# A change to a kernel

A Trainium2 kernel in raw Bass. Each change is traced through the code before it is run; then its result is given, and at the end why.

## The inputs

From the reference program:

~~~python
kernel_name = 'mk_prb_d1_jaxref_r4_6372e9'
_drawn_inputs = setup_inputs
def setup_inputs(seed: int=0):
    np.random.seed(seed)
    _w = jnp.asarray
    def _L0_attn_setup():
        import jax, jax.numpy as jnp
        import numpy as np
        EMBED_DIM = 256
        NUM_HEADS = 16
        HEAD_DIM = EMBED_DIM // NUM_HEADS
        NUM_FEATS = 64
        YAT_EPS = 0.1
        BATCH = 4
        SEQ = 1024
        def _spherical_features(x, projection):
            x_norm = x / (jnp.linalg.norm(x, axis=-1, keepdims=True) + 1e-08)
            proj = jnp.einsum('bhsd,hfd->bhsf', x_norm, projection)
            return jax.nn.relu(proj) + YAT_EPS
        key = jax.random.key(seed)
        ks = jax.random.split(key, 6)
        s = 1.0 / np.sqrt(EMBED_DIM)
        return {'x': jax.random.normal(ks[0], (BATCH, SEQ, EMBED_DIM), jnp.float32), 'Wq': jax.random.normal(ks[1], (EMBED_DIM, EMBED_DIM), jnp.float32) * s, 'bq': jnp.zeros((EMBED_DIM,), jnp.float32), 'Wk': jax.random.normal(ks[2], (EMBED_DIM, EMBED_DIM), jnp.float32) * s, 'bk': jnp.zeros((EMBED_DIM,), jnp.float32), 'Wv': jax.random.normal(ks[3], (EMBED_DIM, EMBED_DIM), jnp.float32) * s, 'bv': jnp.zeros((EMBED_DIM,), jnp.float32), 'Wo': jax.random.normal(ks[4], (EMBED_DIM, EMBED_DIM), jnp.float32) * s, 'bo': jnp.zeros((EMBED_DIM,), jnp.float32), 'projection': jax.random.normal(ks[5], (NUM_HEADS, NUM_FEATS, HEAD_DIM), jnp.float32)}
    _L0_attn_in = _L0_attn_setup()
    def _L0_ffn_setup():
        import jax, jax.numpy as jnp
        import numpy as np
        NUM_EXPERTS = 8
        TOP_K = 2
        CAP_RATIO = 1.25
        INIT_STD = 0.02
        key = jax.random.key(seed)
        k1, k2, k3, k4 = jax.random.split(key, 4)
        B, T, H, F = (4, 512, 256, 1024)
        x = jax.random.normal(k1, (B, T, H), jnp.float32)
        router_w = jax.random.normal(k2, (NUM_EXPERTS, H), jnp.float32) * INIT_STD
        w1 = jax.random.normal(k3, (NUM_EXPERTS, H, F), jnp.float32) * INIT_STD
        w2 = jax.random.normal(k4, (NUM_EXPERTS, F, H), jnp.float32) * INIT_STD
        return {'x': x, 'router_w': router_w, 'w1': w1, 'w2': w2}
    _L0_ffn_in = _L0_ffn_setup()
    _d = {'L0_attn_x': _L0_attn_in['x'], 'L0_attn_Wq': _L0_attn_in['Wq'], 'L0_attn_bq': _L0_attn_in['bq'], 'L0_attn_Wk': _L0_attn_in['Wk'], 'L0_attn_bk': _L0_attn_in['bk'], 'L0_attn_Wv': _L0_attn_in['Wv'], 'L0_attn_bv': _L0_attn_in['bv'], 'L0_attn_Wo': _L0_attn_in['Wo'], 'L0_attn_bo': _L0_attn_in['bo'], 'L0_attn_projection': _L0_attn_in['projection'], 'L0_ffn_router_w': _L0_ffn_in['router_w'], 'L0_ffn_w1': _L0_ffn_in['w1'], 'L0_ffn_w2': _L0_ffn_in['w2']}
    _x0 = _d['L0_attn_x']
    _d['L0_attn_x'] = jax.random.normal(jax.random.fold_in(jax.random.key(seed), 1), (8, 1024, 256), dtype=_x0.dtype)
    del _x0
    return _d
def setup_inputs(seed=0):
    import zlib
    import numpy as np
    out = dict(_drawn_inputs(seed))
    spreads = {'L0_attn_bq': (0.0, 0.8),
     'L0_attn_bk': (0.0, 0.8),
     'L0_attn_bv': (0.0, 0.1),
     'L0_attn_bo': (0.0, 0.1)}
    factors = {'L0_attn_Wq': 5.889, 'L0_attn_Wk': 5.289, 'L0_attn_Wv': 2.89, 'L0_attn_projection': 8.0}
    for name, (base, spread) in spreads.items():
        noise = np.random.default_rng([zlib.crc32(name.encode()), seed]).standard_normal(out[name].shape)
        drawn = base * np.exp(spread * noise) if base else spread * noise
        out[name] = jnp.asarray(drawn.astype(out[name].dtype))
    for name, factor in factors.items():
        out[name] = (out[name] * factor).astype(out[name].dtype)
    return out
~~~

## The kernel

This version passes the check below. Parts that the changes do not touch are left out, as marked.

~~~python
from contextlib import ExitStack
import concourse.bass as bass
from concourse import mybir
P = 128
B, S, D = 8, 1024, 256
H, HD, F = 16, 16, 64
E, TOPK, FF = 8, 2, 1024
N = B * S
CAP = int(1.25 * N * TOPK / E) + 1
NT = S // P
HT = NT // 2
HS = HT * P
KC = D // P
PAIRS = H // 2
KVW = 2 * (HD + 1)
WCOLS = 3 * D + E
TS = 256
MT = (N * TOPK + E * (TS - 1)) // TS
RROWS = -(-CAP // TS) * TS
TRASH = E * RROWS
DUMP = TRASH + TS
# ... lines 22 to 27 stand in the diff
assert LASTG >= 5 and NG > 2
W_SCALE = 16.0
R_SCALE = 256.0
H_SCALE = 64.0
P_SCALE = 1.0 / 16.0
EPSF = 0.1 * P_SCALE
MAGIC = 1597463007.0
F32, F16, I32, U32 = mybir.dt.float32, mybir.dt.float16, mybir.dt.int32, mybir.dt.uint32
# ... lines 36 to 40 left out
def prep(*names):
    return [("prep", n) for n in names]
# ... lines 43 to 50 stand in the diff
NTH = {use: n + 1 for part in (PREP, TAIL) for n, use in enumerate(part)}
RANK_AT = {"body": 3, "tail": 1}
SMALL_BANKS = 3
BIG_BANKS = 4
ACT_READS = {"xT0", "xT1", "xT2", "xT3", "oT0", "oT1", "oT2", "oT3", "nrm0", "nrm1", "vsum", "cn"} | {f"v{t}" for t in range(NT)}
# ... lines 56 to 68 left out
class Chain:
    def __init__(self, sem, per):
        self.sem, self.per = sem, per
    def start(self, eng, b):
        self.eng, self.base, self.n = eng, b * self.per, 0
    def step(self, ins):
        self.n += 1
        ins.then_inc(self.sem, 1)
    def wait(self):
        self.eng.wait_ge(self.sem, self.base + self.n)
    def link(self, ins):
        self.step(ins)
        self.wait()
    def end(self):
        assert self.n == self.per, (self.n, self.per)
def moe_attention(nc, x, Wq, bq, Wk, bk, Wv, bv, Wo, bo, proj_t, router_t, w1, w2, out):
    xrows = x.rearrange("b s d -> (b s) d")
    orows = out.rearrange("b s d -> (b s) d")
    xs = nc.dram_tensor("xn_split", [N + P, 2 * D], F16, kind="Internal").ap()
    meta = nc.dram_tensor("slot_table", [META_ROWS, 2], I32, kind="Internal").ap()
    wsplit = nc.dram_tensor("experts_split", [E, P, 4, 2, 1024], F16, kind="Internal").ap()
    with ExitStack() as ctx:
# ... lines 91 to 121 left out
        area = sb("area", [P, AREA // 4], F32)
        cursor = [EXPERT // 2]
        def view(shape, dt):
            n = 1
            for k in shape:
                n *= k
            words = n * (2 if dt == F16 else 4) // 4
            a = area[:, cursor[0]:cursor[0] + words]
            cursor[0] += words
            assert cursor[0] * 4 <= AREA, cursor[0] * 4
            if dt != F32:
                a = a.bitcast(dt)
            names = "abcd"[:len(shape)]
# ... lines 135 to 141 stand in the diff
        q_hl = [view([KC, 2, HS], F16) for _ in range(2)]
        k_hl = [view([KC, 2, HS], F16) for _ in range(2)]
        sq = view([2, KC, HS], F32)
# ... lines 145 to 151 stand in the diff
        rq = view([PAIRS, 2, HS], F16)
        kvt = view([256], F32)
        cs_b = view([H, HD + 1], F32)
        kvf = view([PAIRS, KVW], F32)
        kv_hl = view([2, PAIRS, KVW], F16)
        cn_b = view([H, HD + 1], F32)
        nT = view([HS], F32)
        nsq = view([HT, 4, 8], F32)
        ny = view([HT, 4, 8], F32)
# ... lines 161 to 171 stand in the diff
        mv = view([NT, 2], F32)
        va = view([NT], F32)
        vy = view([NT], F32)
# ... lines 175 to 182 stand in the diff
        mi = view([NT, 8], U32)
        ix = view([2, NT], F32)
        oh = view([2, NT, E], F32)
        m16 = view([NT + 1, E], F16)
# ... lines 187 to 193 left out
        gate = view([2, NT], F32)
# ... lines 195 to 201 stand in the diff
        raw_p = stage[:, KC * (WCOLS + D):KC * (WCOLS + D + 512)].rearrange("p (m n) -> p m n", m=KC)
        clear = rk_near[:, 0].rearrange("p a b -> p (a b)").bitcast(I32)[:, 0:2 * DUMP // P]
        zero_rows = rk_near[:, 1].rearrange("p a b -> p (a b)").bitcast(F16)[:, 0:2 * D]
# ... lines 205 to 219 left out
        norm_guess = sem("norm_guess")
        pool_norm = sem("pool_norm")
        norm_ready = sem("norm_ready")
# ... lines 223 to 226 left out
        x_loaded = [sem(f"x_loaded{i}") for i in range(2)]
# ... lines 228 to 230 left out
        resid_ready = sem("resid_ready")
        xn_ready = sem("xn_ready")
        xs_stored = [sem(f"xs_stored{i}") for i in range(2)]
        prep_filled, attn_filled = sem("prep_filled"), sem("attn_filled")
        prep_read, attn_read = sem("prep_read"), sem("attn_read")
# ... lines 236 to 244 left out
        feat_filled = sem("feat_filled")
        feat_relu = sem("feat_relu")
# ... lines 247 to 256 left out
        o_ready, o_high = sem("o_ready"), sem("o_high")
        o_split = sem("o_split")
# ... lines 259 to 262 left out
        dve_prep, dve_attn, dve_table = sem("dve_prep"), sem("dve_attn"), sem("dve_table")
# ... lines 264 to 274 left out
        def small_ap(phase, part, name, b, eng=None):
# ... lines 276 to 280 left out
        def nth(part, name, b):
# ... lines 282 to 287 stand in the diff
            return ap[bass.ds(first, count), :]
        def hold(eng, s, value):
            eng.wait_ge(s, value)
# ... lines 291 to 293 left out
        def w_load(sp, e, c):
            if c < 2:
                src = w1_rows[bass.ds(e * D + c * P, P), :]
                dst = w_raw[c % 2]
            else:
                src = w2_rows[bass.ds(e * FF + (c - 2) * 4 * P, 4 * P), :].rearrange("(c p) d -> p c d", p=P)
                dst = w_raw[c % 2].rearrange("p (c d) -> p c d", c=4)
            if c >= 2:
                hold(sp, w_lo, e * 4 + c - 1)
            sp.dma_start(dst, src).then_inc(w_in[c % 2], 16)
        def w_store(sp, e, c):
            dst = ws_rows[bass.ds(e * P, P), c, :]
# ... lines 306 to 314 stand in the diff
            sp.dma_start(dst, xhl[half].rearrange("p t h n -> p t (h n)")).then_inc(xs_stored[half], 16)
        def out_store(sp, b, k):
            dst = orows[bass.ds(b * S + k * 2 * P, 2 * P), :].rearrange("(t p) d -> p t d", p=P)
            wait_read(sp, "attn", f"out{k}", b, hold)
# ... lines 319 to 324 stand in the diff
            w_load(sp, b, 2)
            if body:
# ... lines 327 to 343 stand in the diff
        def rows_turn(sp, t):
# ... lines 345 to 348 left out
                sp.dma_start_transpose(moe_xT[t % XT][:, :, a * P:(a + 1) * P], xg[:, t % XR, a, :]).then_inc(rows_turned[t % XT], 16)
# ... lines 350 to 357 stand in the diff
            sp.dma_start(raw_o, Wo.rearrange("(k p) n -> p k n", p=P)).then_inc(weights_loaded, 16)
            sp.dma_start(bv_col[:, :], bv.rearrange("(k p) -> p k", p=P), allow_slow_non_contiguous=True).then_inc(weights_loaded, 16)
            sp.dma_start(bo_row, bo.rearrange("(a n) -> a n", a=1)).then_inc(weights_loaded, 16)
# ... lines 361 to 365 left out
            for l in range(H // KC):
                sp.dma_start(raw_p[l * HD:(l + 1) * HD, :, l * F:(l + 1) * F], per_head[l]).then_inc(proj_loaded, 16)
            sp.wait_ge(slots_cleared, 1)
            sp.dma_start(meta[0:DUMP, :].rearrange("(p a) c -> p (a c)", p=P), clear[:, 0:2 * DUMP // P]).then_inc(table_cleared, 16)
# ... lines 370 to 377 stand in the diff
                for side in range(2):
                    sp.dma_start(bo_two[hl:hl + 1, side * D:(side + 1) * D], bo_hl[0:1, hl, :]).then_inc(bias_placed, 16)
            sp_turn(sp, 0, "body")
            for b in range(1, B - 2):
# ... lines 382 to 385 left out
            for e in range(E):
                if e == 1:
# ... lines 388 to 390 left out
                    wait_read(sp, "attn", "out3", B - 1)
                    for n in range(2):
                        sp.wait_ge(out_stored[n], 16 * 2 * B)
                    sp.wait_ge(meta_stored, 16 * TOPK * NT * B)
# ... lines 395 to 404 left out
        def w_high(act, e, c, first=False):
# ... lines 406 to 411 left out
        def qk_read_half(act, b, half, n0=0, n1=4):
            for n in range(n0, n1):
                side, m = n // 2, n % 2
                act.wait_ge(qk_filled, b * QK_USES + half * 4 + n + 1)
                nc.scalar.activation(sq[:, side, m, :], big[n][:, :], ACT.Square,
                                     bias=bqk_w[:, side, m:m + 1]).then_inc(qk_squared, 1)
                nc.scalar.activation((q_hl, k_hl)[side][half][:, m, 0, :], big[n][:, :], ACT.Identity,
                                     bias=bqk_w[:, side, m:m + 1]).then_inc(qk_high, 1)
# ... lines 420 to 427 left out
        def q_relu(act, b, half):
            for p_ in range(PAIRS):
                n = 2 * NT + half * PAIRS + p_
                act.wait_ge(feat_filled, b * FEAT_USES + n + 1)
                nc.scalar.activation(rq[:, p_, 0, :], big[n % BIG_BANKS][:, :], ACT.Relu).then_inc(feat_relu, 1)
        def take(act, phase, part, name, b):
            act.wait_ge(filled[part], nth(part, name, b))
            return small_ap(phase, part, name, b)
        def xn_high(act, b, half, first=False):
# ... lines 437 to 439 left out
            nc.scalar.copy(xhl[half][:, :, 0, :], xn).then_inc(xn_split, 1)
        def xT_copy(act, phase, b, half):
            for j in range(2):
                src = f16(take(act, phase, "prep", f"xT{2 * half + j}", b)).rearrange("p (t c q) -> p c t q", t=2, c=4)
                dst = xT[half].rearrange("p c (t q) -> p c t q", q=P)[:, :, 2 * j:2 * j + 2, :]
                nc.scalar.copy(dst, src).then_inc(prep_taken, 1)
        def v_copy(act, phase, b, t):
            nc.scalar.copy(v32[:, t, :], take(act, phase, "prep", f"v{t}", b)[:, 0:D + E]).then_inc(prep_taken, 1)
        def squares_copy(act, phase, b, half):
# ... lines 449 to 470 stand in the diff
                nc.scalar.copy(oT[:, 2 * j:2 * j + 2], src).then_inc(attn_taken, 1)
        def act_turn(act, b, phase, first=False):
# ... lines 473 to 477 left out
            nc.scalar.activation(eg, dl, ACT.Exp, scale=1.0 / R_SCALE).then_inc(gate_exp, 1)
# ... lines 479 to 488 left out
            nc.scalar.copy(cn_b.rearrange("p h d -> p (h d)"), take(act, phase, "attn", "cn", b)[:, 0:H * (HD + 1)]) \
                .then_inc(attn_taken, 1)
            if body:
                xn_high(act, b + 1, 1)
# ... lines 493 to 524 stand in the diff
                act.wait_ge(mh_filled, t * 4 + j + 1)
                if not first:
                    act.wait_ge(mh_split, t * 4 + j - 3)
                nc.scalar.activation(h32[j].rearrange("p a b -> p (a b)"), big[j][:, :], ACT.Silu,
                                     scale=1.0 / R_SCALE).then_inc(mh_silu, 1)
# ... lines 530 to 538 left out
        def _(act):
# ... lines 540 to 550 left out
            v_copy(act, "first", 0, 2)
            v_copy(act, "first", 0, 3)
            qk_read_half(act, 0, 1)
# ... lines 554 to 559 stand in the diff
            act_turn(act, B - 1, "tail")
            wait_read(act, "attn", "out3", B - 1)
            for n in range(2):
                act.wait_ge(out_stored[n], 16 * 2 * B)
# ... lines 564 to 574 left out
        def qk_project(pe, b, half, first):
            for n in range(4):
                t = half * 4 + n
                side, m = n // 2, n % 2
                if half == 1:
                    pe.wait_ge(qk_split, b * QK_USES + n + 1)
                elif not first:
                    pe.wait_ge(qf_split, (b - 1) * QF_USES + 12 + n + 1)
                if n == 0:
                    wait_read(pe, "prep", f"xT{2 * half + 1}", b)
                for i, (wl, xl) in enumerate(PASSES):
                    for k in range(KC):
                        c0 = side * D + m * P
                        mm = nc.tensor.matmul(big[n][:, :], w_hl[:, wl, k, c0:c0 + P], xT[half][:, xl * KC + k, :],
                                              start=(i == 0 and k == 0), stop=(i == 2 and k == KC - 1))
                mm.then_inc(qk_filled, 1)
# ... lines 591 to 690 left out
        def o_transpose(pe, phase, b, half):
            for j in range(2):
                dst = f16(small_ap(phase, "attn", f"oT{2 * half + j}", b, pe)).rearrange("p (t c q) -> p t c q", t=2, c=4)
                if j == 0:
                    pe.wait_ge(o_split, b * 2 + half + 1)
                for tl in range(2):
                    for hl in range(2):
                        for m in range(KC):
                            mm = nc.tensor.transpose(dst[:, tl, hl * KC + m, :],
                                                     o_hl[:, 2 * j + tl, hl, m * P:(m + 1) * P], ident16[:, :])
                mm.then_inc(attn_filled, 1)
# ... lines 702 to 724 left out
        def pe_turn(pe, b, phase):
# ... lines 726 to 744 left out
            mm.then_inc(attn_filled, 1)
# ... lines 746 to 750 left out
            nc.tensor.matmul(dst[:, 0:PAIRS * KVW], cfeat[:, :], kvf.rearrange("p a c -> p (a c)"),
                             start=True, stop=True).then_inc(attn_filled, 1)
# ... lines 753 to 755 left out
            attend(pe, phase, b, HT - 1)
# ... lines 757 to 771 stand in the diff
            else:
                o_project(pe, phase, b, 1)
        def v_and_squares(pe, phase, b, half, attended=None):
# ... lines 775 to 819 left out
        def _(pe):
# ... lines 821 to 847 left out
        def w_low(pool, e, c):
            hold(pool, w_hi, e * 4 + c + 1)
            nc.gpsimd.tensor_tensor(w_st[c % 2][:, 1, :], w_raw[c % 2], w_st[c % 2][:, 0, :], ALU.subtract).then_inc(w_lo, 1)
        def x_low(pool, b, half):
            hold(pool, xn_split, b * 2 + half + 1)
            nc.gpsimd.tensor_tensor(xhl[half][:, :, 1, :], xn, xhl[half][:, :, 0, :], ALU.subtract).then_inc(xl_split, 1)
        def v_total(pool, b):
            wait_read(pool, "prep", "v7", b, hold)
            nc.gpsimd.tensor_tensor(vtmp, v32[:, 0:4, 0:D], v32[:, 4:8, 0:D], ALU.add).then_inc(pool_prep, 1)
            hold(pool, pool_prep, b * 2 + 1)
            nc.gpsimd.tensor_tensor(vtmp[:, 0:2, :], vtmp[:, 0:2, :], vtmp[:, 2:4, :], ALU.add).then_inc(pool_prep, 1)
            hold(pool, pool_prep, b * 2 + 2)
            nc.gpsimd.tensor_tensor(vsum[:, :, 0:HD], vtmp[:, 0, :].rearrange("p (h d) -> p h d", h=H),
# ... lines 861 to 867 stand in the diff
                if apart:
# ... lines 869 to 875 stand in the diff
                link(g.tensor_scalar(nu, nu, -0.5, 1.5, ALU.mult, ALU.add))
# ... lines 877 to 885 stand in the diff
        def pool_turn(pool, b, phase):
# ... lines 887 to 891 left out
            if not body:
                scatter(pool, b)
                w_low(pool, b, 2)
                w_low(pool, b, 3)
# ... lines 896 to 905 stand in the diff
        @block.gpsimd
        def _(pool):
            g = nc.gpsimd
            ch = Chain(pool_first, 20)
# ... lines 910 to 912 left out
            ch.wait()
# ... lines 914 to 922 left out
            ch.wait()
# ... lines 924 to 933 left out
            ch.step(g.iota(tok_i, pattern=[[P, NT]], base=0, channel_multiplier=1))
            ch.step(g.iota(dump_i, pattern=[[1, TOPK], [P * TOPK, NT]], base=DUMP, channel_multiplier=TOPK))
            ch.step(g.memset(vp, 0.0))
            ch.link(g.memset(kvf, 0.0))
# ... lines 938 to 945 stand in the diff
            for b in range(1, B - 1):
                pool_turn(pool, b, "body")
            pool_turn(pool, B - 1, "tail")
            pool.wait_ge(tab_ready, 1)
            pool.wait_ge(kv_tile_done, B * NT)
            pool.wait_ge(meta_stored, 16 * TOPK * NT * B)
            pool.wait_ge(zero_stored, 16)
            for n in range(2):
                pool.wait_ge(xs_stored[n], 16 * B)
            last_row = pool.to_reg(N - 1)
            def meta_load(t, u):
                row = pool.value_load(tab[0:1, 1, bass.ds(t, 1)], min_val=0, max_val=TRASH)
                src = meta[bass.ds(row, TS), :].rearrange("(a p) c -> p a c", p=P)
                pool.dma_start(mt[:, u % GRP, :, :], src).then_inc(meta_in, 16)
# ... lines 960 to 997 left out
        def rsqrt_guess(ch, y, a, u, ready=None):
            ch.link(v.tensor_scalar(u.bitcast(I32), a.bitcast(I32), 1, None, ALU.arith_shift_right))
            ins = v.tensor_scalar(y.bitcast(I32), u.bitcast(I32), -1.0, MAGIC, ALU.mult, ALU.add)
            if ready is None:
                ch.link(ins)
            else:
                ins.then_inc(ready, 1)
        def rsqrt(ch, y, a, u):
            rsqrt_guess(ch, y, a, u)
            for _ in range(3):
# ... lines 1008 to 1025 stand in the diff
        def normalise_rows(dve, b, half, first=False):
            if not (first and half == 0):
# ... lines 1028 to 1034 stand in the diff
            ins.then_inc(xn_ready, 1)
        def drain(dve, phase, part, name, b):
            dve.wait_ge(filled[part], nth(part, name, b))
            return small_ap(phase, part, name, b)
        def qk_halves(dve, b, half, n0=0, n1=4):
            for n in range(n0, n1):
                side, m = n // 2, n % 2
                dst = (q_hl, k_hl)[side][half]
                dve.wait_ge(qk_high, b * QK_USES + half * 4 + n + 1)
                v.scalar_tensor_tensor(dst[:, m, 1, :], big[n][:, :], bqk_w[:, side, m:m + 1], dst[:, m, 0, :],
                                       ALU.add, ALU.subtract).then_inc(qk_split, 1)
        def norms(dve, phase, b, half):
# ... lines 1047 to 1059 stand in the diff
                            rnf.broadcast_to([P, HT, H, HD]), ALU.mult).then_inc(vp_ready, 1)
        def choose(dve, b):
            wait_read(dve, "prep", "v7", b, hold)
# ... lines 1063 to 1065 left out
            cha.wait()
            v.tensor_tensor(dl, mx[:, :, 1], mx[:, :, 0], ALU.subtract).then_inc(gate_in, 1)
            for t in range(NT):
                cha.step(v.max_index(mi[:, t, :], mx[:, t, :], lg[:, t, :]))
            cha.wait()
# ... lines 1071 to 1074 left out
            v.tensor_tensor(m16[:, 0:NT, :], oh[:, 0], oh[:, 1], ALU.add).then_inc(masks_ready, 1)
        def place_read(dve, phase, b):
            src = drain(dve, phase, "attn", "rank", b)
# ... lines 1078 to 1081 left out
        def place(dve, b, first):
            cha.link(v.tensor_tensor(rsel, oh, rank.unsqueeze(1).broadcast_to([P, TOPK, NT, E]), ALU.mult))
            cha.link(v.tensor_reduce(rpos, rsel, AX.X, ALU.add))
            cha.step(v.tensor_scalar(keep, rpos, float(CAP), None, ALU.is_lt))
            cha.link(v.scalar_tensor_tensor(slot, ix, float(RROWS), rpos, ALU.mult, ALU.add))
            cha.link(v.tensor_tensor(slot, slot, dump_f[:, :, :], ALU.subtract))
            cha.link(v.tensor_tensor(slot, slot, keep, ALU.mult))
            cha.link(v.tensor_tensor(slot, slot, dump_f[:, :, :], ALU.add))
            dve.wait_ge(gate_exp, b + 1)
            cha.link(v.tensor_scalar(gate[:, 1, :], eg, 1.0, None, ALU.add))
            cha.link(v.reciprocal(gate[:, 0, :], gate[:, 1, :]))
            cha.link(v.tensor_scalar(gate[:, 0, :], gate[:, 0, :], 1.0 / (H_SCALE * R_SCALE), None, ALU.mult))
            cha.link(v.tensor_tensor(gate[:, 1, :], gate[:, 0, :], eg, ALU.mult))
            if not first:
                dve.wait_ge(meta_stored, b * 16 * TOPK * NT)
            cha.step(v.tensor_copy(rec[:, :, :, 0], tok_f[:, :].unsqueeze(1).broadcast_to([P, TOPK, NT])))
            cha.step(v.tensor_copy(rec[:, :, :, 1].bitcast(F32), gate))
            cha.link(v.tensor_copy(slot_i, slot))
            cha.step(v.tensor_scalar(tok_f[:, :], tok_f[:, :], float(S), None, ALU.add))
            v.tensor_scalar(dump_f[:, :, :], dump_f[:, :, :], float(S * TOPK), None, ALU.add).then_inc(slots_ready, 1)
        def kv_build(dve, phase, b):
            src = drain(dve, phase, "attn", "kvT", b)[:, 0:256].rearrange("p (a c) -> p a c", c=32)
            wait_read(dve, "attn", "vsum", b)
# ... lines 1105 to 1107 left out
            v.tensor_tensor(kvf[rows_[1], :, HD + 1:], src[rows_[1], :, 0:HD + 1], csv[rows_[1], :, 1, :], ALU.add) \
                .then_inc(attn_read, 1)
            wait_read(dve, "attn", "kvT", b)
            v.tensor_copy(kv_hl[:, 0], kvf).then_inc(kvf_ready, 1)
            dve.wait_ge(kvf_ready, b + 1)
            v.tensor_tensor(kv_hl[:, 1], kvf, kv_hl[:, 0], ALU.subtract).then_inc(kv_split, 1)
        def q_low(dve, b, half, p0, p1):
            for p_ in range(p0, p1):
                n = 2 * NT + half * PAIRS + p_
                dve.wait_ge(feat_relu, b * FEAT_USES + n + 1)
# ... lines 1118 to 1147 stand in the diff
                src = drain(dve, phase, "attn", f"out{k}", b)[:, :].rearrange("p (t d) -> p t d", t=2)
                if half == 1:
                    dve.wait_ge(out_stored[k % 2], b * 32 + 16)
# ... lines 1151 to 1173 stand in the diff
            dve.wait_ge(kv_tile_done, (b + 1) * NT)
            v.tensor_copy(kvt, kvbank[:, 0:256]).then_inc(kvt_copied, 1)
            q_low(dve, b, 0, 0, 4)
            kv_build(dve, phase, b)
            q_low(dve, b, 0, 4, PAIRS)
            if body:
                normalise_rows(dve, b + 1, 1)
# ... lines 1181 to 1212 stand in the diff
            ch.start(dve, 0)
# ... lines 1214 to 1226 left out
            dve.wait_ge(vsum_ready, B)
            dve.wait_ge(vp_ready, 2 * B)
# ... lines 1229 to 1248 left out
        def hidden_split(dve, t, u):
            for j in range(4):
                dve.wait_ge(mh_silu, t * 4 + j + 1)
                v.tensor_scalar(hT[u % 2][:, 2 * j:2 * j + 2, 0, :], h32[j], H_SCALE, None, ALU.mult).then_inc(mh_step, 1)
                dve.wait_ge(mh_step, t * 4 + j + 1)
                v.scalar_tensor_tensor(hT[u % 2][:, 2 * j:2 * j + 2, 1, :], h32[j], H_SCALE, hT[u % 2][:, 2 * j:2 * j + 2, 0, :],
                                       ALU.mult, ALU.subtract).then_inc(mh_split, 1)
        @block.vector
        def _(dve):
            ch = Chain(dve_first, 0)
            ch.start(dve, 0)
            v.memset(raw_p, 0.0).then_inc(proj_zeroed, 1)
# ... lines 1261 to 1268 stand in the diff
            ch.step(v.tensor_scalar(bo_row, bo_row, W_SCALE, None, ALU.mult))
            ch.link(v.tensor_scalar(bv_hl[:, 0, :], bv_col[:, :], W_SCALE, None, ALU.mult))
            ch.step(v.scalar_tensor_tensor(bv_hl[:, 1, :], bv_col[:, :], W_SCALE, bv_hl[:, 0, :], ALU.mult, ALU.subtract))
            columns = (slice(0, 3 * D), W_SCALE), (slice(3 * D, WCOLS), R_SCALE)
            for c, scale in columns:
                ch.link(v.tensor_scalar(w_hl[:, 0, :, c], raw_w[:, :, c], scale, None, ALU.mult))
            for n, (c, scale) in enumerate(columns):
                ins = v.scalar_tensor_tensor(w_hl[:, 1, :, c], raw_w[:, :, c], scale, w_hl[:, 0, :, c], ALU.mult, ALU.subtract)
                if n == 0:
                    ch.step(ins)
            ins.then_inc(w_ready, 1)
# ... lines 1280 to 1284 left out
            dve.wait_ge(proj_loaded, 16 * H // KC)
# ... lines 1286 to 1288 left out
            ch.wait()
            dve.wait_ge(table_cleared, 16)
            dve.wait_ge(zero_stored, 16)
            for n, (dst, src, scale) in enumerate(scaled):
                ins = v.scalar_tensor_tensor(dst[:, 1], src, scale, dst[:, 0], ALU.mult, ALU.subtract)
# ... lines 1294 to 1305 stand in the diff
            v.tensor_tensor(bo_hl[0:1, 1, :], bo_row, bo_hl[0:1, 0, :], ALU.subtract).then_inc(bias_split, 1)
            dve_turn(dve, 0, "body", first=True)
            for b in range(1, B - 1):
                dve_turn(dve, b, "body")
            dve_turn(dve, B - 1, "tail")
            wait_read(dve, "attn", "out3", B - 1)
# ... lines 1312 to 1315 left out
            for n in range(2):
                dve.wait_ge(out_stored[n], 16 * 2 * B)
# ... lines 1318 to 1343 left out
~~~

## The check

Each version is built for the chip and then run in the instruction-level simulator with its race detector on. The run must end, and the outputs must be finite and agree with the reference within bounds. A version can fail by a data race, a semaphore race, a deadlock, NaN or inf, wrong values, a read of memory that it has not written, or a refusal by the build. The simulator fills memory that was never written with NaN and refuses most reads of bytes that still belong to an earlier tile.

## Change 1, to the kernel above

~~~diff
--- before.py
+++ after.py
@@ -22,6 +22,7 @@
 META_ROWS = DUMP + N * TOPK
 GRP = 8
 XR = 4
+HALVES = 5
 XT = 4
 NG = -(-MT // GRP)
 LASTG = MT - (NG - 1) * GRP
@@ -43,8 +44,8 @@
 def attn(*names):
     return [("attn", n) for n in names]
 BODY = (attn("rank", "vsum", "kvT") + prep("xT0", "xT1") + attn("cn", "ab0", "ab1", "ab2", "ab3") + prep("xT2", "xT3")
-        + attn("oT0", "oT1", "ab4", "ab5", "ab6", "ab7") + prep("v0", "v1", "nrm0", "v2", "nrmT0", "v3")
-        + attn("out0", "out1", "oT2", "oT3") + prep("v4", "v5") + attn("out2", "out3") + prep("v6", "nrm1", "v7", "nrmT1"))
+        + attn("ab4", "ab5", "ab6", "ab7") + prep("v0", "v1", "nrm0", "v2", "nrmT0", "v3") + attn("oT0", "oT1", "out0", "out1")
+        + attn("oT2", "oT3") + prep("v4", "v5") + attn("out2", "out3") + prep("v6", "nrm1", "v7", "nrmT1"))
 PREP = [u for u in BODY if u[0] == "prep"]
 TAIL = [u for u in BODY if u[0] == "attn"]
 PER = {"prep": len(PREP), "attn": len(TAIL)}
@@ -135,7 +136,7 @@
             if len(shape) > 1:
                 a = a.rearrange(f"p ({' '.join(names)}) -> p {' '.join(names)}", **dict(zip(names, shape)))
             return a
-        x_in = [view([HT, D], F32) for _ in range(2)]
+        x_half = [view([HT, D], F32) for _ in range(HALVES)]
         xn = view([HT, D], F32)
         xhl = [view([HT, 2, D], F16) for _ in range(2)]
         xT = [view([2 * KC, HS], F16) for _ in range(2)]
@@ -145,7 +146,6 @@
         v32 = view([NT, D + E], F32)
         vp = view([NT, H, 32], F32)
         vsum = view([H, HD + 1], F32)
-        resid = view([NT, D], F32)
         rk_near = view([2, KC, 512], F32)
         rk_far = xg.rearrange("p a b c -> p (a b c)").bitcast(F32).rearrange("p (t m n) -> p t m n", t=2, m=KC)
         rk = [rk_near, rk_far]
@@ -161,11 +161,13 @@
         nu = view([HT, 4, 8], F32)
         norm = view([2, HT, 4, 8], F32)
         rn = view([HT, 2, 8], F32)
-        nd = view([HT, H, HD + 1], F32)
+        nd = [view([HT, H, HD + 1], F32) for _ in range(2)]
         dn = view([HT, H], F32)
         o_hl = view([HT, 2, D], F16)
         oT = view([HT, 2 * KC, P], F16)
         osb = [view([2, D], F32) for _ in range(2)]
+        bo_row = osb[0][0:1, 0, :]
+        bo_hl = osb[0][0:1, 1, :].bitcast(F16).rearrange("p (h n) -> p h n", h=2)
         w_raw = [view([1024], F32) for _ in range(2)]
         w_st = [view([2, 1024], F16) for _ in range(2)]
         bn = view([NT, 6], F32)
@@ -175,8 +177,6 @@
         vu = view([NT], F32)
         grow = view([NT], F32)
         shift = view([NT], F32)
-        bo_row = view([D], F32)[0:1, :]
-        bo_hl = view([2, D], F16)
         bo_two = view([2 * D], F16)
         r_ones = view([P], F16)
         mx = view([NT, 8], F32)
@@ -195,7 +195,7 @@
         slot_i = view([2, NT], I32)
         rec = view([2, NT, 2], I32)
         tb = v32.rearrange("p a b -> p (a b)")
-        vtmp = view([4, D], F32)
+        vtmp = rq.rearrange("p a b c -> p (a b c)").bitcast(F32)[:, 0:4 * D].rearrange("p (t n) -> p t n", t=4)
         stage = rq.rearrange("p a b c -> p (a b c)").bitcast(F32)
         raw_w = stage[:, 0:KC * WCOLS].rearrange("p (k n) -> p k n", k=KC)
         raw_o = stage[:, KC * WCOLS:KC * (WCOLS + D)].rearrange("p (k n) -> p k n", k=KC)
@@ -282,6 +282,8 @@
             return b * PER[part] + NTH[(part, name)]
         def wait_read(eng, part, name, b, wait=None):
             (wait or (lambda e, s_, v_: e.wait_ge(s_, v_)))(eng, read[part, reader(name)], reads((part, name), b))
+        def x_in(b, half):
+            return x_half[(2 * b + half) % HALVES]
         def f16(a):
             return a[:, :].bitcast(F16)
         def rows(ap, first, count):
@@ -306,9 +308,13 @@
             hold(sp, w_lo, e * 4 + c + 1)
             sp.dma_start(dst, w_st[c % 2].rearrange("p h n -> p (h n)")).then_inc(w_out[c % 2], 16)
         def x_load(sp, b, half):
-            src = xrows[bass.ds(b * S + half * HS, HS), :].rearrange("(t p) d -> p t d", p=P)
-            hold(sp, resid_ready, (b - 1) * 2 + half + 1)
-            sp.dma_start(x_in[half], src).then_inc(x_loaded[half], 16)
+            src = xrows[b * S + half * HS:b * S + half * HS + HS, :].rearrange("(t p) d -> p t d", p=P)
+            n = 2 * b + half - HALVES
+            if n >= 0:
+                wait_read(sp, "attn", f"out{2 * (n % 2) + 1}", n // 2)
+            if b > 0:
+                sp.wait_ge(x_loaded[half], b * 16)
+            sp.dma_start(x_in(b, half), src).then_inc(x_loaded[half], 16)
         def xs_store(sp, b, half):
             dst = xs[bass.ds(b * S + half * HS, HS), :].rearrange("(t p) n -> p t n", p=P)
             hold(sp, xl_split, b * 2 + half + 1)
@@ -319,6 +325,8 @@
             sp.dma_start(dst, osb[k % 2]).then_inc(out_stored[k % 2], 16)
         def sp_turn(sp, b, phase, x_next=True):
             body = phase == "body"
+            if body and x_next:
+                x_load(sp, b + 2, 0)
             if body:
                 xs_store(sp, b + 1, 0)
             w_store(sp, b, 0)
@@ -327,17 +335,15 @@
                 xs_store(sp, b + 1, 1)
             w_store(sp, b, 1)
             w_load(sp, b, 3)
+            w_store(sp, b, 2)
+            if body:
+                w_load(sp, b + 1, 0)
             out_store(sp, b, 0)
             out_store(sp, b, 1)
-            w_store(sp, b, 2)
-            if body:
-                w_load(sp, b + 1, 0)
             if body and x_next:
-                x_load(sp, b + 2, 0)
+                x_load(sp, b + 2, 1)
             out_store(sp, b, 2)
             out_store(sp, b, 3)
-            if body and x_next:
-                x_load(sp, b + 2, 1)
             w_store(sp, b, 3)
             if body:
                 w_load(sp, b + 1, 1)
@@ -350,8 +356,7 @@
         @block.sync
         def _(sp):
             for half in range(2):
-                sp.dma_start(x_in[half], xrows[half * HS:(half + 1) * HS, :].rearrange("(t p) d -> p t d", p=P)) \
-                    .then_inc(x_loaded[half], 16)
+                x_load(sp, 0, half)
             for n, w in enumerate((Wq, Wk, Wv)):
                 sp.dma_start(raw_w[:, :, n * D:(n + 1) * D], w.rearrange("(k p) n -> p k n", p=P)).then_inc(weights_loaded, 16)
             sp.dma_start(raw_w[:, :, 3 * D:], router_t.rearrange("(k p) n -> p k n", p=P)).then_inc(weights_loaded, 16)
@@ -370,8 +375,8 @@
             sp.dma_start(xs[N:N + P, :], zero_rows).then_inc(zero_stored, 16)
             sp.wait_ge(consts_ready, 1)
             for half in range(2):
+                x_load(sp, 1, half)
                 xs_store(sp, 0, half)
-                x_load(sp, 1, half)
                 w_load(sp, 0, half)
             sp.wait_ge(bias_split, 1)
             for hl in range(2):
@@ -449,22 +454,19 @@
             nc.scalar.copy(nT, take(act, phase, "prep", f"nrm{half}", b)[:, :]).then_inc(prep_taken, 1)
         def resid_rows(act, b, half):
             act.wait_ge(resid_scales, b * 2 + 2)
-            if b > 0:
-                wait_read(act, "attn", f"out{2 * half + 1}", b - 1)
+            x_rows = x_in(b, half)
             for t in range(HT):
                 n = half * HT + t
-                ins = nc.scalar.activation(resid[:, n, :], x_in[half][:, t, :], ACT.Identity, bias=shift[:, n:n + 1],
+                ins = nc.scalar.activation(x_rows[:, t, :], x_rows[:, t, :], ACT.Identity, bias=shift[:, n:n + 1],
                                            scale=grow[:, n:n + 1])
             ins.then_inc(resid_ready, 1)
         def last_copies(act, phase, b):
             v_copy(act, phase, b, HT + 2)
             squares_copy(act, phase, b, 1)
             v_copy(act, phase, b, HT + 3)
-            resid_rows(act, b, 0)
-            resid_rows(act, b, 1)
         def o_hi(act, b, half):
             act.wait_ge(o_ready, b * 2 + half + 1)
-            nc.scalar.copy(o_hl.rearrange("p t l (h d) -> p l t h d", h=H)[:, 0], nd[:, :, :, 0:HD]).then_inc(o_high, 1)
+            nc.scalar.copy(o_hl.rearrange("p t l (h d) -> p l t h d", h=H)[:, 0], nd[half][:, :, :, 0:HD]).then_inc(o_high, 1)
         def oT_copy(act, phase, b, half):
             for j in range(2):
                 src = f16(take(act, phase, "attn", f"oT{2 * half + j}", b)).rearrange("p (t c q) -> p t c q", t=2, c=4)
@@ -493,32 +495,29 @@
             w_high(act, b, 2)
             if not body:
                 w_high(act, b, 3)
-            act.wait_ge(attn_filled, nth("attn", f"ab{HT - 1}", b))
             q_relu(act, b, 1)
             if body:
                 xT_copy(act, phase, b + 1, 1)
-                qk_read_half(act, b + 1, 0, 0, 1)
+                qk_read_half(act, b + 1, 0, 0, 2)
             o_hi(act, b, 0)
-            if body:
-                qk_read_half(act, b + 1, 0, 1, 2)
-            oT_copy(act, phase, b, 0)
             if body:
                 qk_read_half(act, b + 1, 0, 2, 4)
                 v_copy(act, phase, b + 1, 0)
                 v_copy(act, phase, b + 1, 1)
                 squares_copy(act, phase, b + 1, 0)
                 v_copy(act, phase, b + 1, 2)
+                v_copy(act, phase, b + 1, 3)
+            oT_copy(act, phase, b, 0)
             o_hi(act, b, 1)
             if body:
-                v_copy(act, phase, b + 1, 3)
-            if body:
+                resid_rows(act, b + 1, 0)
+                qk_read_half(act, b + 1, 1, 0, 4)
                 w_high(act, b, 3)
-                qk_read_half(act, b + 1, 1, 0, 2)
+                resid_rows(act, b + 1, 1)
             oT_copy(act, phase, b, 1)
             if body:
                 v_copy(act, phase, b + 1, HT)
                 v_copy(act, phase, b + 1, HT + 1)
-                qk_read_half(act, b + 1, 1, 2, 4)
                 last_copies(act, phase, b + 1)
         def silu(act, t, u, first):
             for j in range(4):
@@ -554,6 +553,8 @@
             v_copy(act, "first", 0, HT)
             v_copy(act, "first", 0, HT + 1)
             last_copies(act, "first", 0)
+            for half in range(2):
+                resid_rows(act, 0, half)
             act_turn(act, 0, "body", first=True)
             for b in range(1, B - 1):
                 act_turn(act, b, "body")
@@ -757,15 +758,15 @@
             q_features(pe, b, 1, 1)
             if body:
                 x_transpose(pe, phase, b + 1, 1)
-                qk_project(pe, b + 1, 0, False)
-            o_transpose(pe, phase, b, 0)
             for t in range(HT, NT):
                 attend(pe, phase, b, t)
             if body:
+                qk_project(pe, b + 1, 0, False)
                 v_and_squares(pe, phase, b + 1, 0)
+            o_transpose(pe, phase, b, 0)
+            if body:
+                qk_project(pe, b + 1, 1, False)
             o_project(pe, phase, b, 0)
-            if body:
-                qk_project(pe, b + 1, 1, False)
             o_transpose(pe, phase, b, 1)
             if body:
                 v_and_squares(pe, phase, b + 1, 1, attended=b)
@@ -861,7 +862,7 @@
                                     vtmp[:, 1, :].rearrange("p (h d) -> p h d", h=H), ALU.add).then_inc(vsum_ready, 1)
         def norm_refine(pool, b, half):
             g = nc.gpsimd
-            steps = [(b * 2 + half) * 13]
+            steps = [b * 13]
             def link(ins, apart=False):
                 ins.then_inc(pool_norm, 1)
                 steps[0] += 1
@@ -869,7 +870,7 @@
                     hold(pool, pool_norm, steps[0])
                 else:
                     pool.wait_ge(pool_norm, steps[0])
-            hold(pool, norm_guess, b * 2 + half + 1)
+            hold(pool, norm_guess, b + 1)
             for _ in range(3):
                 link(g.tensor_tensor(nu, nsq, ny, ALU.mult))
                 link(g.tensor_tensor(nu, nu, ny, ALU.mult), apart=True)
@@ -877,9 +878,9 @@
                 link(g.tensor_tensor(ny, ny, nu, ALU.mult))
             link(g.tensor_tensor(nu, nsq, ny, ALU.mult), apart=True)
             g.tensor_scalar(norm[:, half], nu, 1e-8 * W_SCALE, None, ALU.add).then_inc(norm_ready, 1)
-        def scatter(pool, b, n0=0, n1=TOPK * NT):
+        def scatter(pool, b):
             pool.wait_ge(slots_ready, b + 1)
-            for n in range(n0, n1):
+            for n in range(TOPK * NT):
                 k, t = n // NT, n % NT
                 nc.gpsimd.indirect_dma_start(meta, bass.IndirectOffsetOnAxis(slot_i[:, k, t:t + 1], 0),
                                              rec[:, k, t, :], None).then_inc(meta_stored, 16)
@@ -896,10 +897,7 @@
                 return
             x_low(pool, b + 1, 1)
             w_low(pool, b, 2)
-            pool.wait_ge(attn_filled, nth("attn", f"ab{NT - 1}", b))
-            scatter(pool, b, 0, 8)
-            norm_refine(pool, b + 1, 0)
-            scatter(pool, b, 8, 16)
+            scatter(pool, b)
             w_low(pool, b, 3)
             norm_refine(pool, b + 1, 1)
             v_total(pool, b + 1)
@@ -938,8 +936,7 @@
             assert ch.n == ch.per, ch.n
             for half in range(2):
                 x_low(pool, 0, half)
-            for half in range(2):
-                norm_refine(pool, 0, half)
+            norm_refine(pool, 0, 1)
             v_total(pool, 0)
             pool.wait_ge(table_cleared, 16)
             pool_turn(pool, 0, "body")
@@ -1008,18 +1005,20 @@
                 ch.link(v.tensor_tensor(u, a, y, ALU.mult))
                 ch.link(v.scalar_tensor_tensor(u, u, -0.5, y, ALU.mult, ALU.mult))
                 ch.link(v.scalar_tensor_tensor(y, u, 1.5, y, ALU.add, ALU.mult))
-        chp, cha = Chain(dve_prep, 28 + 2 * (3 + 1) + 2), Chain(dve_attn, 18 + 2 + 16 + 1 + 2 * (4 + 2))
+        chp, cha = Chain(dve_prep, 0), Chain(dve_attn, 0)
         def row_sums(dve, b):
             for half in range(2):
                 hold(dve, x_loaded[half], (b + 1) * 16)
             for t in range(NT):
-                chp.step(v.bn_stats(bn[:, t, :], x_in[t // HT][:, t % HT, :]))
-            hold(dve, dve_prep, chp.base + chp.n)
+                chp.step(v.bn_stats(bn[:, t, :], x_in(b, t // HT)[:, t % HT, :]))
+            chp.wait()
             for t in range(NT):
                 chp.step(v.bn_aggr(mv[:, t, :], bn[:, t, :]))
-        def row_factors(dve):
+        def row_factors(dve, b):
             chp.wait()
             chp.link(v.tensor_scalar(va, mv[:, :, 1], 1e-5, None, ALU.add))
+            if b > 0:
+                dve.wait_ge(resid_ready, b * 2)
             rsqrt(chp, vy, va, vu)
             v.tensor_scalar(grow, vy, 1.0, None, ALU.add).then_inc(resid_scales, 1)
             v.scalar_tensor_tensor(shift, mv[:, :, 0], -1.0, vy, ALU.mult, ALU.mult).then_inc(resid_scales, 1)
@@ -1028,7 +1027,7 @@
                 dve.wait_ge(xl_split, b * 2 + half)
             for t in range(HT):
                 n = half * HT + t
-                ins = v.tensor_scalar(xn[:, t, :], x_in[half][:, t, :], mv[:, n, 0:1], vy[:, n:n + 1],
+                ins = v.tensor_scalar(xn[:, t, :], x_in(b, half)[:, t, :], mv[:, n, 0:1], vy[:, n:n + 1],
                                       ALU.subtract, ALU.mult)
                 if t < HT - 1:
                     chp.step(ins)
@@ -1047,13 +1046,24 @@
             src = drain(dve, phase, "prep", f"nrmT{half}", b)[:, :].rearrange("p (t g c) -> p t g c", t=HT, g=4)
             v.tensor_copy(nsq, src[:, :, :, 0:8]).then_inc(prep_read, 1)
             wait_read(dve, "prep", f"nrmT{half}", b)
-            rsqrt_guess(chp, ny, nsq, nu, ready=norm_guess)
+            if half == 1:
+                rsqrt_guess(chp, ny, nsq, nu, ready=norm_guess)
+                return
+            rsqrt_guess(chp, ny, nsq, nu)
+            for step in range(3):
+                chp.link(v.tensor_tensor(nu, nsq, ny, ALU.mult))
+                chp.link(v.scalar_tensor_tensor(ny, nu, -0.5, ny, ALU.mult, ALU.mult) if step == 2 else
+                         v.scalar_tensor_tensor(nu, nu, -0.5, ny, ALU.mult, ALU.mult))
+                chp.link(v.scalar_tensor_tensor(ny, ny, 1.5, nu, ALU.add, ALU.mult) if step == 2 else
+                         v.scalar_tensor_tensor(ny, nu, 1.5, ny, ALU.add, ALU.mult))
+            chp.link(v.tensor_scalar(norm[:, 0], ny, 1e-8 * W_SCALE, None, ALU.add))
         def v_over_norm(dve, b, half, ch):
             ts = slice(half * HT, (half + 1) * HT)
             wait_read(dve, "prep", f"v{half * 4 + 3}", b)
             dst = vp[:, ts]
             rnf = rn.rearrange("p t g e -> p t (g e)").unsqueeze(3)
-            dve.wait_ge(norm_ready, b * 2 + half + 1)
+            if half == 1:
+                dve.wait_ge(norm_ready, b + 1)
             ch.link(v.reciprocal(rn, norm[:, half, :, 2:4, :]))
             ch.step(v.tensor_copy(dst[:, :, :, HD:HD + 1], rnf))
             v.tensor_tensor(dst[:, :, :, 0:HD], v32[:, ts, 0:D].rearrange("p t (h d) -> p t h d", d=HD),
@@ -1118,30 +1128,29 @@
                 v.scalar_tensor_tensor(rq[:, p_, 1, :], big[n % BIG_BANKS][:, :], 0.0, rq[:, p_, 0, :],
                                        ALU.max, ALU.subtract).then_inc(qf_split, 1)
         def constant_part(dve, b, half):
-            if half == 0:
-                wait_read(dve, "attn", "cn", b)
-            else:
-                dve.wait_ge(o_split, b * 2 + 1)
+            wait_read(dve, "attn", "cn", b)
+            if b > 0:
+                dve.wait_ge(o_split, b * 2 - 1 + half)
             for t in range(HT):
-                ins = v.tensor_tensor(nd[:, t], norm[:, half, t, 0:2, :].rearrange("p g e -> p (g e)").unsqueeze(2)
+                ins = v.tensor_tensor(nd[half][:, t], norm[:, half, t, 0:2, :].rearrange("p g e -> p (g e)").unsqueeze(2)
                                       .broadcast_to([P, H, HD + 1]), cn_b, ALU.mult)
                 cha.step(ins)
             cha.wait()
         def attend_drain(dve, phase, b, t):
             src = drain(dve, phase, "attn", f"ab{t}", b)[:, 0:H * (HD + 1)].rearrange("p (h d) -> p h d", h=H)
-            v.tensor_tensor(nd[:, t % HT], src, nd[:, t % HT], ALU.add).then_inc(attn_read, 1)
+            v.tensor_tensor(nd[t // HT][:, t % HT], src, nd[t // HT][:, t % HT], ALU.add).then_inc(attn_read, 1)
         def normalise(dve, b, half):
             wait_read(dve, "attn", f"ab{half * 4 + 3}", b)
             nq = norm[:, half, :, 0:2, :].rearrange("p t g e -> p t (g e)")
-            cha.link(v.scalar_tensor_tensor(dn, nq, 1e-6 * P_SCALE * P_SCALE, nd[:, :, :, HD], ALU.mult, ALU.max))
+            cha.link(v.scalar_tensor_tensor(dn, nq, 1e-6 * P_SCALE * P_SCALE, nd[half][:, :, :, HD], ALU.mult, ALU.max))
             cha.link(v.reciprocal(dn, dn))
-            ndv = nd.rearrange("p t h d -> p (t h) d")[:, :, 0:HD]
+            ndv = nd[half].rearrange("p t h d -> p (t h) d")[:, :, 0:HD]
             v.tensor_tensor(ndv, ndv, dn.rearrange("p t h -> p (t h)").unsqueeze(2).broadcast_to([P, HT * H, HD]),
                             ALU.mult).then_inc(o_ready, 1)
         def o_low(dve, b, half):
             dve.wait_ge(o_high, b * 2 + half + 1)
             ohv = o_hl.rearrange("p t l (h d) -> p l t h d", h=H)
-            v.tensor_tensor(ohv[:, 1], nd[:, :, :, 0:HD], ohv[:, 0], ALU.subtract).then_inc(o_split, 1)
+            v.tensor_tensor(ohv[:, 1], nd[half][:, :, :, 0:HD], ohv[:, 0], ALU.subtract).then_inc(o_split, 1)
         def out_drain(dve, phase, b, half, first):
             for j in range(2):
                 k = 2 * half + j
@@ -1151,23 +1160,17 @@
                 elif not first:
                     dve.wait_ge(out_stored[k % 2], b * 32)
                 dve.wait_ge(resid_ready, b * 2 + half + 1)
-                v.scalar_tensor_tensor(osb[k % 2], src, 1.0 / (R_SCALE * W_SCALE), resid[:, 2 * k:2 * k + 2, :], ALU.mult, ALU.add) \
+                v.scalar_tensor_tensor(osb[k % 2], src, 1.0 / (R_SCALE * W_SCALE), x_in(b, half)[:, 2 * j:2 * j + 2, :], ALU.mult, ALU.add) \
                     .then_inc(attn_read, 1)
         def dve_turn(dve, b, phase, first=False):
             body = phase == "body"
-            cha.start(dve, b)
             choose(dve, b)
-            if body:
-                chp.start(dve, b + 1)
-                row_sums(dve, b + 1)
             if not body:
                 place_read(dve, phase, b)
                 place(dve, b, first)
             v_over_norm(dve, b, 1, cha)
             if body:
-                row_factors(dve)
                 normalise_rows(dve, b + 1, 0)
-            if body:
                 place_read(dve, phase, b)
             else:
                 tile_table(dve)
@@ -1181,32 +1184,32 @@
             constant_part(dve, b, 0)
             for t in range(HT):
                 attend_drain(dve, phase, b, t)
-            q_low(dve, b, 1, 0, PAIRS)
-            normalise(dve, b, 0)
-            if body:
-                place(dve, b, first)
-                qk_halves(dve, b + 1, 0, 0, 1)
-            o_low(dve, b, 0)
+            q_low(dve, b, 1, 0, 4)
             constant_part(dve, b, 1)
+            q_low(dve, b, 1, 4, PAIRS)
             for t in range(HT, NT):
                 attend_drain(dve, phase, b, t)
             if body:
-                qk_halves(dve, b + 1, 0, 1, 4)
+                place(dve, b, first)
+            normalise(dve, b, 0)
+            if body:
+                qk_halves(dve, b + 1, 0, 0, 2)
+            o_low(dve, b, 0)
             normalise(dve, b, 1)
             if body:
+                qk_halves(dve, b + 1, 0, 2, 4)
                 norms(dve, phase, b + 1, 0)
+                v_over_norm(dve, b + 1, 0, chp)
             o_low(dve, b, 1)
+            if body:
+                qk_halves(dve, b + 1, 1, 0, 4)
             out_drain(dve, phase, b, 0, first)
-            if body:
-                qk_halves(dve, b + 1, 1, 0, 2)
-                v_over_norm(dve, b + 1, 0, chp)
-                qk_halves(dve, b + 1, 1, 2, 3)
+            if body and b + 2 < B:
+                row_sums(dve, b + 2)
+                row_factors(dve, b + 2)
             out_drain(dve, phase, b, 1, first)
             if body:
-                qk_halves(dve, b + 1, 1, 3, 4)
                 norms(dve, phase, b + 1, 1)
-                chp.end()
-            cha.end()
         def tile_table(dve):
             K = RROWS // TS
             ch = Chain(dve_table, 0)
@@ -1261,8 +1264,9 @@
             ch.step(v.memset(carry[:, :], 0.0))
             ch.step(v.memset(m16[:, NT, :], 0.0))
             chp.start(dve, 0)
+            cha.start(dve, 0)
             row_sums(dve, 0)
-            row_factors(dve)
+            row_factors(dve, 0)
             normalise_rows(dve, 0, 0, first=True)
             dve.wait_ge(weights_loaded, 16 * 9)
             ch.step(v.tensor_scalar(bqk_w[:, :, :], bqk[:, :, :], W_SCALE, None, ALU.mult))
@@ -1294,12 +1298,13 @@
                 if n == 0:
                     ch.step(ins)
             ins.then_inc(consts_ready, 1)
-            for half in range(2):
-                qk_halves(dve, 0, half)
-                if half == 1:
-                    v_over_norm(dve, 0, 0, chp)
-                norms(dve, "first", 0, half)
-            chp.end()
+            qk_halves(dve, 0, 0)
+            norms(dve, "first", 0, 0)
+            v_over_norm(dve, 0, 0, chp)
+            qk_halves(dve, 0, 1)
+            norms(dve, "first", 0, 1)
+            row_sums(dve, 1)
+            row_factors(dve, 1)
             dve.wait_ge(bias_through, 1)
             ch.link(v.scalar_tensor_tensor(bo_row, kvbank[0:1, 0:D], 1.0 / R_SCALE, bo_row, ALU.mult, ALU.add))
             ch.link(v.tensor_copy(bo_hl[0:1, 0, :], bo_row))
~~~

### Trace

1. The diff, in order.
   - `HALVES = 5`. BODY moves oT0 and oT1 behind v3.
   - `x_half` has 5 slots; `resid` goes; `nd` becomes two buffers.
   - `bo_row`/`bo_hl` alias `osb[0]`; `vtmp` aliases `rq`.
   - `x_load` waits on `out` reads and on its own previous load. The SP turn is reordered.
   - `resid_rows` works in place. `o_hi` uses `nd[half]`.
   - ACT turn: the wait for `ab{HT-1}` before `q_relu(act, b, 1)` goes; copies are reordered.
   - PE turn reordered. Pool refines only half 1 and loses its ab7 wait.
   - Chains get `per` 0. `row_factors` waits on `resid_ready`. Half-0 norms are computed on DVE.
   - DVE turn and prologue reordered.

2. PSUM order. BODY indices are: rank 0, vsum 1, kvT 2, xT0 3, xT1 4, cn 5, ab0–3 6–9, xT2/3 10–11, ab4–7 12–15, v0 16, v1 17, nrm0 18, v2 19, nrmT0 20, v3 21, oT0/1 22–23, out0/1 24–25, oT2/3 26–27, v4/5 28–29, out2/3 30–31, then v6, nrm1, v7, nrmT1. That is 36, twelve rounds of 3 banks. PE now runs attends 4–7, `v_and_squares(b+1,0)`, `o_transpose(b,0)`, `o_project(b,0)`, `o_transpose(b,1)`: the same order. The tail order agrees too.

3. Can that order deadlock? oT1 (23) needs nrmT0 (20) read by DVE in `norms(b+1,0)`, which follows `normalise(b,1)`; that needs only ab7. oT0 needs v2 taken; ACT takes v2 and v3 before `oT_copy(b,0)`. `v_over_norm(b+1,0)` needs v3 taken, also before it. `qk_read_half(b+1,0,0,2)` needs `qk_project(b+1,0)`, behind attends 4–7, which DVE drains first. No cycle.

4. The x slots. Load (b,half) replaces index n = 2b+half−5. For b=2, half 0: n = −1, slot 4, no wait. For (2,1): n = 0, slot 0, wait out1 of batch 0. For (7,1): n = 10, batch 5 half 0, wait out1 of 5. The last reader of a half is `out_drain` with k = 2·half+1, so the wait names it. In turn b, DVE waits for both `x_loaded` at 16(b+3) after `out_drain(b,0)`; SP issues the half-1 load after `out_store(b,1)`, which needs only that drain. The w_store/w_load pair ahead needs `w_low(b,2)`, available earlier.

5. In-place residual: could ACT overwrite x before DVE has normalised it? `resid_scales` alone would allow it, but ACT runs `xn_high(act, b + 1, 1)` earlier in its turn, after `xn_ready`. DVE is strict FIFO, so every read of both halves has finished. `grow`/`shift` are rewritten only after `dve.wait_ge(resid_ready, b * 2)`; for batch 2 that is 4, met by `resid_rows(1,1)`, which waits on nothing DVE does later. In the prologue `row_factors(1)` wants 2; ACT gives it after `last_copies`.

6. Norms. Half 0, last step: nu = a·y, ny = −0.5·a·y², ny = (ny+1.5)·nu = sqrt(a); then epsilon. That equals Pool's `nsq*ny` form. Every dependent pair is linked. Does Pool still use `nu` when DVE writes it for b+1? `v_over_norm(b,1)` waited `norm_ready` at b+1 earlier in turn b. Pool's count is 3·4+1 = 13 per batch, matching `steps = [b * 13]`.

7. `nd`. `constant_part(b,0)` waits `o_split` 2b−1 and half 1 waits 2b: batch b−1's halves, after ACT's `o_hi` reads. Closed.

8. Chains: each starts once, n keeps growing, and `wait` compares with the running total. `end` is no longer called.

9. Space: x +12288, nd +4352, resid −8192, vtmp −4096, bo −2048: net +2304 bytes. The constant AREA is in left-out lines; no total can be formed. `bo_hl` is [1,2,256] F16 over 1 KiB, legal. `osb[0]` is next written by `out_drain(0,0)`; the PE lines that wait for the placed bias are left out.

10. The removed ACT wait. `rq` is one buffer, `view([PAIRS, 2, HS], F16)`, with no half index. `q_relu(act, b, 1)` writes `rq[:, p_, 0, :]` over half 0's features, which PE attends 0–3 read. The old `act.wait_ge(attn_filled, nth("attn", f"ab{HT - 1}", b))` held ACT until ab3 was done. What holds it now? Before `q_relu(b,1)` ACT takes cn (before ab0 in the order), does `xn_high` and `w_high(b,2)`; none covers ab3.

11. Inside `q_relu` the only wait is `feat_filled` at b·FEAT_USES + 2·NT + 8 + p_ + 1. Its features go to `big[n % 4]`, independent of the small bank of an attend. PE issues half 1's features in two groups: `q_features(pe, b, 1, 1)` stands after `attend(pe, phase, b, HT - 1)`. The first group is in left-out lines; the lone call for HT−1 suggests it is issued before that attend, filling big banks freed by `q_low(b,0,4,PAIRS)`. If so, `feat_filled` reaches the value for p_ = 0 while attend 3 has still to read `rq[:, 0]`. The Trainium skill's TensorE page gives matmuls program-order completion, so an increment ahead of attend 3 proves nothing about it.

12. Could DVE protect it? `q_low(b,1,0,4)` follows `attend_drain` 0–3, so the low halves are ordered, but ACT's Relu comes before and waits for no drain. For p_ 4–7 the second group follows attend 3 and is safe. The exposed writes are p_ 0–3, high halves.

13. `vtmp` on `rq`: `v_total` waits v7, filled after attends 4–7. Its reads against `q_relu(b+1,0)` depend on left-out ACT/PE order; open. Pool's removed ab7 wait guards no shown buffer: scatter waits `slots_ready`.

14. Weighing: queues, counts and algebra close. The unguarded overwrite of `rq` in step 10 remains, present from batch 0 and resting on where the first feature group sits. No earlier hang or build fault appears. The forecast is a data race on `rq` between ACT's Relu of half 1 and PE's attend of half 0.

Verdict before the run: it fails with a data race (chance of passing: 27 in 100).

### Result

The version failed with a data race.

~~~text
RaceCondition: Single-core race (core 0)
WRITE(area) without proper synchronization with prior op READ(area) which is PE instruction #609, but this WRITE is only synchronized with PE instructions through #600.
Prior Instruction I-3842 :  PE Matmult out=[dt.float32@bank1_set:[[512, 128], [1, 34]]] in=[dt.float16@area_set+68080:[[92992, 128], [1, 34]], dt.float16@area_set+58400:[[92992, 128], [1, 128]]] start_tensor_calc=False stop_tensor_calc=False tile_size=(128, 128) tile_position=(0, 0) 
Current Instruction I-782 : ACT Activation wait:S[feat_filled]>=25 out=[dt.float16@area_set+58016:[[92992, 128], [1, 512]]] in=[dt.float32@bank2_set:[[512, 128], [1, 512]], 0, 1, 0] func=ActivationFunctionType.Relu  update:S[feat_relu]++1
~~~

## Trying a fix

Steps 10 to 12 found it: wait 25 is batch 0, half 1, `p_` 0; the read at 58400 lies 384 past 58016, attend 3's columns. ACT needs the dropped ab3 wait. Step 13 left the `vtmp` reuse open, so half 0 waits for `vsum_ready`.

~~~diff
--- before.py
+++ after.py
@@ -432,4 +432,6 @@
                                      big[j][:, :].rearrange("p (t m f) -> p t m f", t=2, m=KC), ACT.Relu).then_inc(feat_relu, 1)
         def q_relu(act, b, half):
+            if half == 0:
+                act.wait_ge(vsum_ready, b + 1)
             for p_ in range(PAIRS):
                 n = 2 * NT + half * PAIRS + p_
@@ -496,4 +498,5 @@
             if not body:
                 w_high(act, b, 3)
+            act.wait_ge(attn_filled, nth("attn", f"ab{HT - 1}", b))
             q_relu(act, b, 1)
             if body:
~~~

The ab3 count orders every half-0 read of `rq` before the half-1 Relu, and DVE drains ab0 to ab3 before it needs those features, so no cycle forms. The Pool total of batch b is issued in turn b-1, or in the prologue for batch 0, so the `vsum_ready` wait can be met. Aliases and orders that rest on left-out lines, and the space total, remain the risk; a pass is likelier than not. Chance of passing: 73 in 100.

The patched version passed the check.

The run passes with both waits; the patched version was not run on a chip. The ab3 wait cures the fault and gives up the overlap of the half-1 Relu with attend 3, whose read the message names. The `vsum_ready` wait guesses at left-out lines: the message does not call for it, and its need is not proven.

## Why change 1 failed

The deciding rule is from the code and the message: a wait covers only PE work up to its increment, so a count of newly filled features says nothing of a later matmul that still reads the old ones. Before the change `act.wait_ge(attn_filled, nth("attn", f"ab{HT - 1}", b))` protected this call. A chip could be harmed: the Trainium skill's page "Trainium Architecture — The Big Picture" calls unsynchronised concurrent access to the same memory a real hazard.

The trace in hindsight. The forecast was right. Steps 10 to 12 decided it, with the right buffer, writer, reader and removed wait. The 36 uses, 13 Pool steps and +2304 bytes recount correctly. Step 11 rested on left-out lines for the first feature group; the message bears it out for `p_` 0, with #600 before #609. Step 12's claim that `p_` 4–7 are safe also rests on an unprinted split and was not run separately. Step 9's doubt over space is settled, since the failing version was built and reached the simulator, so `assert cursor[0] * 4 <= AREA` held. Its doubt over `osb[0]` applies to the patched version too, and there the race detector found no fault. Step 13's doubt over `vtmp` depends on left-out ACT/PE order.

To carry over. When a wait before an in-place refill of a single buffer is removed, check that some remaining wait, direct or through another engine, still orders the refill after the last read of the old contents it overwrites; here `feat_filled` reported only the new input, while attend 3 still had to read `rq`.
